# A change to a kernel

A Trainium2 kernel in raw Bass. Each change is traced through the code before it is run; then its result is given, and at the end why.

## The inputs

From the reference program:

~~~python
kernel_name = 'mk_recurrent_d1_jaxref_r4_f7f2bd'
_drawn_inputs = setup_inputs
def setup_inputs(seed: int=0):
    np.random.seed(seed)
    _w = jnp.asarray
    def _L0_attn_setup():
        import jax, jax.numpy as jnp
        import numpy as np
        B, S, HMODEL = (2, 1024, 512)
        NH, HD, K = (16, 128, 4)
        RMS_EPS = 1e-05
        L2_EPS = 1e-06
        def causal_conv_silu(x, w):
            Kw = w.shape[1]
            xp = jnp.pad(x, ((0, 0), (Kw - 1, 0), (0, 0)))
            out = sum((w[:, i] * xp[:, i:i + x.shape[1], :] for i in range(Kw)))
            return jax.nn.silu(out)
        def l2norm(x):
            return x * jax.lax.rsqrt(jnp.sum(x * x, axis=-1, keepdims=True) + L2_EPS)
        key = jax.random.key(seed)
        ks = jax.random.split(key, 10)
        def p(k, shape, std=0.02):
            return jax.random.normal(k, shape, jnp.float32) * std
        return {'x': jax.random.normal(ks[0], (B, S, HMODEL), jnp.float32), 'Wq': p(ks[1], (NH * HD, HMODEL)), 'Wk': p(ks[2], (NH * HD, HMODEL)), 'Wv': p(ks[3], (NH * HD, HMODEL)), 'Wb': p(ks[4], (NH, HMODEL)), 'Wo': p(ks[5], (HMODEL, NH * HD)), 'conv_q': p(ks[6], (NH * HD, K), 0.3), 'conv_k': p(ks[7], (NH * HD, K), 0.3), 'conv_v': p(ks[8], (NH * HD, K), 0.3), 'rms_w': jnp.ones((HD,), jnp.float32)}
    _L0_attn_in = _L0_attn_setup()
    def _L0_ffn_setup():
        import jax, jax.numpy as jnp
        import numpy as np
        DIM_IN = 512
        DIM_HIDDEN = 2048
        key = jax.random.key(seed)
        k_x, k_g, k_u, k_d = jax.random.split(key, 4)
        s_in = 1.0 / np.sqrt(DIM_IN)
        s_hid = 1.0 / np.sqrt(DIM_HIDDEN)
        x = jax.random.normal(k_x, (4, 512, DIM_IN), dtype=jnp.float32)
        w_gate = jax.random.uniform(k_g, (DIM_HIDDEN, DIM_IN), jnp.float32, -s_in, s_in)
        w_up = jax.random.uniform(k_u, (DIM_HIDDEN, DIM_IN), jnp.float32, -s_in, s_in)
        w_down = jax.random.uniform(k_d, (DIM_IN, DIM_HIDDEN), jnp.float32, -s_hid, s_hid)
        return {'x': x, 'w_gate': w_gate, 'w_up': w_up, 'w_down': w_down}
    _L0_ffn_in = _L0_ffn_setup()
    _d = {'L0_attn_x': _L0_attn_in['x'], 'L0_attn_Wq': _L0_attn_in['Wq'], 'L0_attn_Wk': _L0_attn_in['Wk'], 'L0_attn_Wv': _L0_attn_in['Wv'], 'L0_attn_Wb': _L0_attn_in['Wb'], 'L0_attn_Wo': _L0_attn_in['Wo'], 'L0_attn_conv_q': _L0_attn_in['conv_q'], 'L0_attn_conv_k': _L0_attn_in['conv_k'], 'L0_attn_conv_v': _L0_attn_in['conv_v'], 'L0_attn_rms_w': _L0_attn_in['rms_w'], 'L0_ffn_w_gate': _L0_ffn_in['w_gate'], 'L0_ffn_w_up': _L0_ffn_in['w_up'], 'L0_ffn_w_down': _L0_ffn_in['w_down']}
    _x0 = _d['L0_attn_x']
    _d['L0_attn_x'] = jax.random.normal(jax.random.fold_in(jax.random.key(seed), 1), (2, 1024, 512), dtype=_x0.dtype)
    del _x0
    return _d
def setup_inputs(seed=0):
    import zlib
    import numpy as np
    out = dict(_drawn_inputs(seed))
    spreads = {'L0_attn_rms_w': (1.0, 0.6)}
    factors = {'L0_attn_Wb': 4.337}
    for name, (base, spread) in spreads.items():
        noise = np.random.default_rng([zlib.crc32(name.encode()), seed]).standard_normal(out[name].shape)
        drawn = base * np.exp(spread * noise) if base else spread * noise
        out[name] = jnp.asarray(drawn.astype(out[name].dtype))
    for name, factor in factors.items():
        out[name] = (out[name] * factor).astype(out[name].dtype)
    return out
~~~

## The kernel

This version passes the check below. Parts that the changes do not touch are left out, as marked.

~~~python
from contextlib import ExitStack
import concourse.bass as bass
from concourse import mybir
F32 = mybir.dt.float32
F32R = mybir.dt.float32r
ALU = mybir.AluOpType
ACT = mybir.ActivationFunctionType
AX_X = mybir.AxisListType.X
P = 128
B, S, DM = 2, 1024, 512
NH, HD, KW = 16, 128, 4
DH = 2048
KT = DM // P
HG = 4
NG = NH // HG
BLK = 2 * P
NBLK = B * S // BLK
SPG = S // BLK
STEPS = NG * B * SPG
GROUPS = STEPS // SPG
# ... lines 21 to 27 stand in the diff
def causal_masks(nc, eng, done, ident, upper, upper_diag, below1, above1, level_masks):
    n = 0
    def keep(t, op, base, pattern, mult, fill=0.0):
# ... lines 31 to 52 left out
def phase_normalise(nc, ctx, x, wb, xT, const, sqrt_beta):
    NT = B * S // P
    with ExitStack() as own:
        sb = lambda name, shape, dt=F32: own.enter_context(nc.sbuf_tensor(name, shape, dt))
        sem = lambda name: ctx.enter_context(nc.semaphore(name))
        two = range(2)
# ... lines 59 to 188 left out
def phase_attention(nc, ctx, w, wo, rms, xT, part, const, sqrt_beta):
    with ExitStack() as own:
        sb = lambda name, shape, dt=F32: own.enter_context(nc.sbuf_tensor(name, shape, dt))
        sem = lambda name: ctx.enter_context(nc.semaphore(name))
        bank = lambda name, shape: own.enter_context(nc.psum_tensor(name, shape, F32))
# ... lines 194 to 198 left out
        wo_sb = sb("wo_sb", [P, HG, DM])
# ... lines 200 to 203 left out
        squares = [sb(f"squares{u}", [P, 2, BLK]) for u in range(2)]
        kT = sb("kT", [P, HG, BLK])
        vT = sb("vT", [P, HG, BLK])
        qT = [sb(f"qT{u}", [P, HG, BLK]) for u in range(2)]
        k_sum = sb("k_sum", [P, 2, HG])
        k_rsqrt = sb("k_rsqrt", [P, 2, HG])
        k_scale = sb("k_scale", [P, 2, HG])
        v_scale = sb("v_scale", [P, 2, HG])
        q_term = [sb(f"q_term{u}", [P, 2, HG]) for u in range(4)]
        two = range(2)
        k_nat = [[sb(f"k_nat{u}{x}", [P, HG, P]) for x in two] for u in two]
# ... lines 215 to 234 left out
        staged = [sb(f"staged{x}", [P, DM]) for x in two]
        power = sb("a_power", [P, 2 * HG])
# ... lines 237 to 243 stand in the diff
        x_loaded = [sem(f"x_loaded{u}") for u in two]
        w_loaded = [sem(f"w_loaded{u}") for u in two]
        w_hi_done, w_lo_done = sem("w_hi_done"), sem("w_lo_done")
        wo_loaded, rms_loaded = sem("wo_loaded"), sem("rms_loaded")
        stored = [sem(f"a_stored{x}") for x in two]
# ... lines 249 to 256 stand in the diff
        g_hi_done = [sem(f"g_hi_done{x}") for x in two]
        diag_done = [sem(f"diag_done{x}") for x in two]
        y_clear = [sem(f"y_clear{x}") for x in two]
        i_less_t = [sem(f"i_less_t{x}") for x in two]
        v_mm, v_done, p_mm, p_done = sem("v_mm"), sem("v_done"), sem("p_mm"), sem("p_done")
        ks_mm, resid_done, upd_mm, upd_done, state_mm, state_done, o_mm, o_done = (sem(n) for n in (
            "ks_mm", "resid_done", "upd_mm", "upd_done", "state_mm", "state_done", "o_mm", "o_done"))
        osq_done, osum_steps, ofac_done, onorm_done = (sem(n) for n in (
            "osq_done", "osum_steps", "ofac_done", "onorm_done"))
        turn_mm, turn_done, out_mm, out_done = (sem(n) for n in (
# ... lines 267 to 278 stand in the diff
            t = {"k": kT, "v": vT, "q": qT[u]}[KINDS[j]]
            return t[:, 2 * (j % 2):2 * (j % 2) + 2, :]
        def per_head(t, x):
            return t[:, x, :].unsqueeze(2).broadcast_to([P, HG, P])
# ... lines 283 to 286 left out
        def second_half(t, m):
            return t.rearrange("p h (b k j) -> p h b k j", k=2, j=m)[:, :, :, 1, :]
# ... lines 289 to 306 stand in the diff
                sp.dma_start(xb[c % 2][:].bitcast(F32), xT[(s // 4) % 2 * 4 + c])\
                    .then_inc(x_loaded[c % 2], 16)
# ... lines 309 to 314 left out
            load_x(1, 1)
            for j in range(2, PAIRS):
# ... lines 317 to 323 stand in the diff
                        sp.wait_ge(w_lo_done, PAIRS * grp + j - 1)
                        load_w(grp, j)
                next_group = A and not (isinstance(s, int) and not 0 <= s < STEPS - 2)
                if A and not (isinstance(s, int) and s + 2 >= STEPS):
                    if not (isinstance(s, int) and s < 0):
                        sp.wait_ge(proj_mm, PAIRS * (s + 1))
                        load_x(s + 2, (c + 2) % 4)
                if next_group and c == 2:
# ... lines 332 to 349 stand in the diff
        @block.tensor
        def _(pe):
            mm = nc.tensor.matmul
            pe.wait_ge(consts, 3)
            pe.wait_ge(ident_done, 1)
            def project(s, c, lo, hi):
                for n in range(lo, hi):
# ... lines 357 to 360 left out
                    if n % 24 == 0:
                        if j == 0:
                            pe.wait_ge(x_loaded[c % 2], 16 * ((s - c % 2) // 2 + 1))
                        pe.wait_ge(w_lo_done, PAIRS * (s // SPG) + j + 1)
                        if not (isinstance(s, int) and s == 0 and j < 2):
                            pe.wait_ge(raw_done, PAIRS * s + j - 1)
                    weights = (w_hi, w_hi, w_lo)[r]
                    last = mm(ps_a[u][:, t, :], weights[:, j, t, k, :], xb[c % 2][:, (0, 1, 0)[r], k, :],
# ... lines 369 to 411 stand in the diff
                           first_half(y[:], LEVELS[i])[:, h], start=True, stop=True)
                    for h in range(HG):
                        last = mm(out[:, 256 + 64 * h:320 + 64 * h], y[:, h, :],
                                  second_half(U_hi[x][:], LEVELS[i])[:, h], start=True, stop=True)
# ... lines 416 to 423 left out
                else:
                    for h in range(HG):
                        mm(out[:, h * P:(h + 1) * P], T_hi[x][:, h, :], ident_hi[:], start=True, stop=False)
                        last = mm(out[:, h * P:(h + 1) * P], R[x][:, h, :], G_hi[x][:, h, :],
                                  start=False, stop=True)
                last.then_inc(inv_mm[x], 1)
# ... lines 430 to 440 stand in the diff
            def scores(s, c, x):
                u = c % 2
                if x == 0:
                    pe.wait_ge(silu_done, PAIRS * s + 6)
# ... lines 445 to 451 stand in the diff
                last.then_inc(p_mm, 1)
            def scan_ks(r, c, x):
                u, n = c % 2, 2 * r + x
                if x == 0:
# ... lines 456 to 486 stand in the diff
                if x == 0:
                    pe.wait_ge(p_done, 2 * r + 2)
                for h in range(HG):
                    mm(ps_s[1][:, h, :], qT[u][:, h, x * P:(x + 1) * P], state[x][:, h, :],
# ... lines 491 to 559 stand in the diff
            act.wait_ge(rms_loaded, 16)
            def split_w(grp, j):
                act.wait_ge(w_loaded[j % 2], 16 * (PAIRS // 2 * grp + j // 2 + 1))
# ... lines 563 to 566 left out
            def copy_raw(s, c, j):
# ... lines 568 to 575 left out
                nc.scalar.activation(raw[j % 2][:, :, KW - 1:], ps_a[j % 2][:], ACT.Copy)\
                    .then_inc(raw_done, 1)
            def silu(s, c, j):
# ... lines 579 to 587 stand in the diff
                        act.wait_ge(o_mm, 2 * (s - 2) + 2)
                nc.scalar.activation(dest(j, c % 2), conv[j % 2][:], ACT.Silu).then_inc(silu_done, 1)
            def inverse(s, c, x, hop):
# ... lines 591 to 601 stand in the diff
                    return
# ... lines 603 to 617 stand in the diff
                                                 ACT.Copy, scale=-1.0)
# ... lines 619 to 624 stand in the diff
                if not (isinstance(r, int) and n == 0):
                    act.wait_ge(o_mm, n)
                nc.scalar.activation(upd[:], ps_s[1][:], ACT.Copy).then_inc(upd_done, 1)
# ... lines 628 to 633 left out
            def copy_turned(r, x):
                n = 2 * r + x
                act.wait_ge(turn_mm, n + 1)
                if not (isinstance(r, int) and n == 0):
                    act.wait_ge(out_mm, n)
                nc.scalar.activation(o_chn[:], ps_s[0][:], ACT.Copy, scale=rms_sb[:]).then_inc(turn_done, 1)
            def copy_out(r, x):
                n = 2 * r + x
                act.wait_ge(out_mm, n + 1)
                if not (isinstance(r, int) and r == 0):
                    act.wait_ge(stored[x], 16 * r)
                nc.scalar.activation(staged[x][:], ps_s[1][:].rearrange("p h d -> p (h d)"), ACT.Copy)\
# ... lines 646 to 673 stand in the diff
                        if A and hop == SILU[j]:
                            silu(s + 1, (c + 1) % 4, j)
                    if A and c in SPLIT_HI and hop in SPLIT_HI[c] and \
                            not (isinstance(s, int) and not 0 <= s < STEPS - 2):
                        split_w((s - c) // SPG + 1, SPLIT_HI[c][hop])
            run_slots(slot, act)
        @block.gpsimd
        def _(pool):
# ... lines 682 to 689 left out
            pool.wait_ge(consts, 3)
# ... lines 691 to 697 stand in the diff
                pool.wait_ge(inv_done[x], HOPS * s + RESIDUAL)
                if not (isinstance(s, int) and s < 2):
# ... lines 700 to 702 left out
            def diagonals(s, x):
                if not (isinstance(s, int) and s == 0):
                    pool.wait_ge(inv_mm[x], HOPS * s)
                for k, t in ((1, T_hi[x]), (0, U_hi[x])):
                    column = ident[:].rearrange("p (c k) -> p c k", k=2)[:, :, k]
                    last = nc.gpsimd.tensor_tensor(t[:].rearrange("p h (c k) -> p h c k", k=2)[:, :, :, k],
# ... lines 709 to 725 stand in the diff
                nc.gpsimd.tensor_tensor(o_fac[x][:], o_var[x][:], power[:, 0:HG], ALU.pow)\
                    .then_inc(ofac_done, 1)
                pool.wait_ge(ofac_done, n + 1)
                if not (isinstance(r, int) and n == 0):
                    pool.wait_ge(turn_mm, n)
                nc.gpsimd.tensor_tensor(o_work[:], o_raw[x][:],
                                        o_fac[x][:].unsqueeze(2).broadcast_to([P, HG, P]), ALU.mult)\
                    .then_inc(onorm_done, 1)
            def square_o(r, x):
                n = 2 * r + x
                pool.wait_ge(o_done, n + 1)
# ... lines 737 to 774 stand in the diff
            tt = nc.vector.tensor_tensor
            dve.wait_ge(zeros, 2)
            nc.vector.tensor_copy(ident_hi[:], ident[:]).then_inc(ident_done, 1)
            nc.vector.tensor_copy(state[0][:], state[0][:]).then_inc(state_done, 1)
# ... lines 779 to 786 left out
            def convolve(s, c, j, half):
# ... lines 788 to 797 left out
                for k in range(3 * half, 3 * half + 3):
# ... lines 799 to 801 left out
                    nc.vector.scalar_tensor_tensor(
                        conv[u][:, t, :], raw[u][:, t, i:i + BLK], taps[:, j, t, i:i + 1],
                        conv[u][:, t, :], ALU.mult, ALU.add).then_inc(conv_steps, 1)
                if half == 1:
                    nc.vector.tensor_copy(halo[:, j], raw[u][:, :, BLK:]).then_inc(conv_steps, 1)
            def inverse(s, c, x, hop):
# ... lines 808 to 820 stand in the diff
                                    for k in two)
                    for k, (part_k, mask) in enumerate(((below, below1), (above, above1))):
                        tt(part_k, ps.rearrange("p h (c k) -> p h c k", k=2)[:, :, :, k],
                           all_heads(mask, P // 2), ALU.mult).then_inc(base_steps[x], 1)
# ... lines 825 to 832 left out
                elif hop == RESIDUAL:
                    dve.wait_ge(i_less_t[x], s + 1)
                    tt(R[x][:].rearrange("p h t -> p (h t)"), U[u][x][:].rearrange("p h t -> p (h t)"), out[:],
                       ALU.subtract).then_inc(inv_done[x], 1)
                elif hop == RESIDUAL + 1:
# ... lines 838 to 845 stand in the diff
                    dve.wait_ge(y_clear[x], len(LEVELS) * s + i + 1)
# ... lines 847 to 853 stand in the diff
            def values(s, c, x):
# ... lines 855 to 860 stand in the diff
                if not (isinstance(s, int) and s < 2):
                    dve.wait_ge(o_mm, 2 * (s - 2) + x + 1)
                tt(pT[u][x][:], ps_vp[:], all_heads(upper_diag, P), ALU.mult).then_inc(p_done, 1)
# ... lines 864 to 881 left out
            def sum_o(r, c, x):
# ... lines 883 to 886 left out
                dve.wait_ge(qsum_read, r + 1)
                if not (isinstance(r, int) and r == 0):
                    dve.wait_ge(ofac_done, n - 1)
                nc.vector.scalar_tensor_tensor(o_var[x][:], o_sum[x][:], 1.0 / HD, q_term[c][:, x, :],
# ... lines 891 to 938 stand in the diff
            run_slots(slot, dve)
def phase_feed_forward(nc, ctx, x, wf, xT, part, out):
# ... lines 941 to 945 left out
    with ExitStack() as own:
        sb = lambda name, shape, dt=F32: own.enter_context(nc.sbuf_tensor(name, shape, dt))
        sem = lambda name: ctx.enter_context(nc.semaphore(name))
        bank = lambda name, shape: own.enter_context(nc.psum_tensor(name, shape, F32))
        two = range(2)
# ... lines 951 to 1137 left out
        part = nc.dram_tensor("part", (2 * STEPS, P, DM), F32, kind="Internal").ap()
        ident = sb("ident", [P, P])
# ... lines 1140 to 1144 left out
        sqrt_beta = sb("sqrt_beta", [P, NG, 2 * NBLK * HG])
# ... lines 1146 to 1165 left out
    wo = np.ascontiguousarray(a(L0_attn_Wo).reshape(DM, NG, HG, P).transpose(1, 3, 2, 0))
# ... lines 1167 to 1181 left out
~~~

## The check

Each version is built for the chip and then run in the instruction-level simulator with its race detector on. The run must end, and the outputs must be finite and agree with the reference within bounds. A version can fail by a data race, a semaphore race, a deadlock, NaN or inf, wrong values, a read of memory that it has not written, or a refusal by the build. The simulator fills memory that was never written with NaN and refuses most reads of bytes that still belong to an earlier tile. The race detector takes semaphore waits and drains, with what follows from them, as order. Queue order serves between TensorE's matmuls and transposes, except in the row-tile case below; on another engine it does not order a compute instruction's write after an earlier compute instruction's read, whatever the distance. It also counts as data races, when nothing orders them, two engines on one PSUM bank and 32-partition quadrant, reads included; two matmuls from different row tiles of one tiling mode into one bank and quadrant; and two Pool instructions in which different Q7 cores both read or both write the same 16 partitions, the cores being counted from each operand's start partition. A wait on an engine's compute instruction covers its earlier compute instructions. Most reads of SBUF or PSUM bytes last written under another tensor's name are refused, padding included.

## Change 1, to the kernel above

~~~diff
--- before.py
+++ after.py
@@ -21,7 +21,7 @@
 PAIRS = 3 * HG // 2
 WPAIR = 2 * (KT * P + KW)
 LEVELS = [2, 4, 8, 16, 32, 64]
-RESIDUAL = 3 + 2 * len(LEVELS)
+RESIDUAL = 2 + 2 * len(LEVELS)
 HOPS = RESIDUAL + 3
 AHEAD, DMA_AHEAD = 2, 16
 LN_EPS, RMS_EPS, L2_EPS = 1e-5, 1e-5, 1e-6
@@ -237,7 +237,7 @@
         ones = sb("a_ones", [P, 1])
         zero = sb("a_zero", [P, HG])
         ps_a = [bank(f"ps_a{u}", [P, 2, BLK]) for u in two]
-        ps_sum = bank("ps_sum", [P, 2, 2, HG])
+        ps_sum = bank("ps_sum", [P, 2, HG])
         ps_inv = [bank(f"ps_inv{x}", [P, 512]) for x in two]
         ps_vp = bank("ps_vp", [P, HG, P])
         ps_s = [bank(f"ps_s{u}", [P, HG, P]) for u in two]
@@ -249,8 +249,9 @@
         consts, zeros, ident_done = sem("a_consts"), sem("a_zeros"), sem("a_ident_done")
         proj_mm, raw_done, conv_steps, silu_done = (sem(n) for n in (
             "proj_mm", "raw_done", "conv_steps", "silu_done"))
-        sq_done, ksum_mm, qsum_mm, ksum_read, qsum_read, kpow_done, kscale_ready = (sem(n) for n in (
-            "sq_done", "ksum_mm", "qsum_mm", "ksum_read", "qsum_read", "kpow_done", "kscale_ready"))
+        k_turned, k_raw_done, k_squared, k_summed, kpow_done, kscale_ready, k_scaled = (sem(n) for n in (
+            "k_turned", "k_raw_done", "k_squared", "k_summed", "kpow_done", "kscale_ready", "k_scaled"))
+        q_squared, qsum_mm, qsum_read = sem("q_squared"), sem("qsum_mm"), sem("qsum_read")
         inv_mm = [sem(f"inv_mm{x}") for x in two]
         inv_done = [sem(f"inv_done{x}") for x in two]
         base_steps = [sem(f"base_steps{x}") for x in two]
@@ -267,12 +268,12 @@
             "turn_mm", "turn_done", "out_mm", "out_done"))
         block = own.enter_context(nc.Block())
         ident, upper, upper_diag, below1, above1, level_masks = const["masks"]
-        PROJECT = [22, 0, 6, 7, 0, 0, 7, 20, 7, 0, 14, 15, 14, 0, 14, 18, 0, 0]
-        RAW = [3, 8, 11, 12, 15, 16]
-        CONV_A, CONV_B = RAW, [4, 9, 12, 13, 16, 17]
-        SILU = [5, 10, 13, 14, 17, 17]
-        SPLIT_HI = {2: {7: 0, 10: 1}, 3: {0: 2, 3: 3, 6: 4, 9: 5}}
-        SPLIT_LO = {2: {8: 0, 11: 1}, 3: {1: 2, 4: 3, 7: 4, 10: 5}}
+        PROJECT = [12, 0, 0, 0, 24, 8, 24, 8, 0, 16, 20, 12, 0, 16, 4, 0, 0]
+        RAW = [5, 7, 8, 11, 12, 15]
+        CONV_A, CONV_B = RAW, [6, 8, 9, 12, 13, 16]
+        SILU = [7, 9, 10, 13, 14, 16]
+        SPLIT_HI = {2: {8: 0, 10: 1}, 3: {0: 2, 3: 3, 6: 4, 9: 5}}
+        SPLIT_LO = {2: {9: 0, 11: 1}, 3: {1: 2, 4: 3, 7: 4, 10: 5}}
         CONV_STEPS = 2 * KW
         KINDS = "kkvvqq"
         def dest(j, u):
@@ -289,18 +290,15 @@
         def packed(t, m):
             return t.rearrange("p (h b j) -> p h b j", h=HG, j=m)
         def run_slots(emit, eng):
-            emit(-1, 3, True, False, False, False)
-            emit(0, 0, True, True, False, False)
-            emit(1, 1, True, True, True, False)
+            emit(-1, 3, True, False, False)
+            emit(0, 0, True, True, False)
+            emit(1, 1, True, True, True)
             with eng.Fori(0, GROUPS - 1) as g:
                 for c in (2, 3, 4, 5):
-                    emit(4 * g + c, c % 4, True, True, True, True)
-            emit(STEPS - 2, 2, True, True, True, True)
-            emit(STEPS - 1, 3, False, True, True, True)
-            emit(STEPS, 0, False, False, True, True)
-            emit(STEPS + 1, 1, False, False, False, True)
-        def group_of(s, c):
-            return (s - c) // SPG
+                    emit(4 * g + c, c % 4, True, True, True)
+            emit(STEPS - 2, 2, True, True, True)
+            emit(STEPS - 1, 3, False, True, True)
+            emit(STEPS, 0, False, False, True)
         @block.sync
         def _(sp):
             def load_x(s, c):
@@ -317,7 +315,7 @@
                 sp.wait_ge(w_lo_done, j - 1)
                 load_w(0, j)
             sp.dma_start(wo_sb[:], wo[0]).then_inc(wo_loaded, 16)
-            def slot(s, c, A, INV, SCAN, POST):
+            def slot(s, c, A, INV, SCAN):
                 def load_more(pairs):
                     grp = (s - c) // SPG + 1
                     for j in pairs:
@@ -332,18 +330,17 @@
                     load_more((0, 1))
                 if next_group and c == 3:
                     load_more((3,))
-                if POST:
-                    sp.wait_ge(out_done, 2 * (s - 2) + 2)
-                    sp.dma_start(part[2 * (s - 2) + 1], staged[1][:]).then_inc(stored[1], 16)
-                    if c == 1 and not (isinstance(s, int) and s > STEPS - 1):
-                        sp.dma_start(wo_sb[:], wo[(s // SPG) // 2]).then_inc(wo_loaded, 16)
+                if c == 1 and SCAN and not (isinstance(s, int) and s < 4):
+                    sp.wait_ge(out_mm, 2 * (s - 1))
+                    sp.dma_start(wo_sb[:], wo[(s // SPG) // 2]).then_inc(wo_loaded, 16)
                 if next_group and c == 2:
                     load_more((2,))
                 if next_group and c == 3:
                     load_more((4, 5))
                 if SCAN:
-                    sp.wait_ge(out_done, 2 * (s - 1) + 1)
-                    sp.dma_start(part[2 * (s - 1)], staged[0][:]).then_inc(stored[0], 16)
+                    for x in two:
+                        sp.wait_ge(out_done, 2 * (s - 1) + x + 1)
+                        sp.dma_start(part[2 * (s - 1) + x], staged[x][:]).then_inc(stored[x], 16)
             run_slots(slot, sp)
             for x in two:
                 sp.wait_ge(stored[x], 16 * STEPS)
@@ -369,43 +366,48 @@
                               start=(k == 0 and r == 0), stop=(k == KT - 1 and r == 2))
                     if n % 24 == 23:
                         last.then_inc(proj_mm, 1)
-            def sum_squares(q, s, i, first):
-                n = 4 * s + 2 * q + i
-                pe.wait_ge(sq_done, n + 1)
-                if i == 0 and not first:
-                    pe.wait_ge(ksum_read if q else qsum_read, s + 1 if q else s)
+            def sum_squares(s, i):
+                pe.wait_ge(q_squared, 2 * s + i + 1)
+                if i == 0 and not (isinstance(s, int) and s == 0):
+                    pe.wait_ge(qsum_read, s)
                 for t in range(2):
                     for x in two:
-                        last = mm(ps_sum[:, q, x, 2 * i + t:2 * i + t + 1],
+                        last = mm(ps_sum[:, x, 2 * i + t:2 * i + t + 1],
                                   squares[i][:, t, x * P:(x + 1) * P], ones[:], start=True, stop=True)
-                last.then_inc(qsum_mm if q else ksum_mm, 1)
+                last.then_inc(qsum_mm, 1)
+            def turn_k(s, c, x):
+                if x == 0:
+                    pe.wait_ge(silu_done, PAIRS * s + 2)
+                    if not (isinstance(s, int) and s == 0):
+                        pe.wait_ge(p_done, 2 * s)
+                else:
+                    pe.wait_ge(k_raw_done, 2 * s + 1)
+                for h in range(HG):
+                    last = nc.tensor.transpose(ps_vp[:, h, :], kT[:, h, x * P:(x + 1) * P], ident[:])
+                last.then_inc(k_turned, 1)
             def inverse(s, c, x, hop):
                 u = c % 2
                 out = ps_inv[x]
                 if not (isinstance(s, int) and s == 0 and hop == 0):
                     pe.wait_ge(inv_done[x], HOPS * s + hop)
                 if hop == 0:
-                    pe.wait_ge(silu_done, PAIRS * s + 2)
-                    for h in range(HG):
-                        last = nc.tensor.transpose(out[:, h * P:(h + 1) * P],
-                                                   kT[:, h, x * P:(x + 1) * P], ident[:])
-                elif hop == 1:
+                    pe.wait_ge(k_scaled, 2 * s + x + 1)
                     for h in range(HG):
                         last = nc.tensor.transpose(out[:, h * P:(h + 1) * P], k_nat[u][x][:, h, :], ident[:])
-                elif hop == 2:
+                elif hop == 1:
                     for h in range(HG):
                         last = mm(out[:, h * P:(h + 1) * P], k_chn[u][x][:, h, :], k_chn[u][x][:, h, :],
                                   start=True, stop=True)
-                elif hop < RESIDUAL and hop % 2 == 1:
-                    i = (hop - 3) // 2
-                    if hop == 3:
+                elif hop < RESIDUAL and hop % 2 == 0:
+                    i = (hop - 2) // 2
+                    if hop == 2:
                         pe.wait_ge(g_hi_done[x], s + 1)
                         pe.wait_ge(diag_done[x], s + 1)
                     for h in range(HG):
                         last = mm(out[:, 64 * h:64 * h + 64], G_hi[x][:, h, :],
                                   first_half(T_hi[x][:], LEVELS[i])[:, h], start=True, stop=True)
                 elif hop < RESIDUAL:
-                    i = (hop - 3) // 2
+                    i = (hop - 2) // 2
                     y = Y[x][i % 2]
                     for h in range(HG):
                         mm(out[:, 64 * h:64 * h + 64], U_hi[x][:, h, :],
@@ -430,11 +432,10 @@
             def values(s, c, x):
                 if x == 0:
                     pe.wait_ge(silu_done, PAIRS * s + 4)
-                if x == 1 or not (isinstance(s, int) and s == 0):
-                    if x:
-                        pe.wait_ge(v_done, 2 * s + 1)
-                    else:
-                        pe.wait_ge(p_done, 2 * s)
+                if x:
+                    pe.wait_ge(v_done, 2 * s + 1)
+                else:
+                    pe.wait_ge(k_raw_done, 2 * s + 2)
                 for h in range(HG):
                     last = nc.tensor.transpose(ps_vp[:, h, :], vT[:, h, x * P:(x + 1) * P], ident[:])
                 last.then_inc(v_mm, 1)
@@ -445,7 +446,7 @@
                     pe.wait_ge(v_done, 2 * s + 2)
                 else:
                     pe.wait_ge(p_done, 2 * s + 1)
-                pe.wait_ge(inv_done[x], HOPS * s + 2)
+                pe.wait_ge(inv_done[x], HOPS * s + 1)
                 for h in range(HG):
                     last = mm(ps_vp[:, h, :], k_chn[u][x][:, h, :], qT[u][:, h, x * P:(x + 1) * P],
                               start=True, stop=True)
@@ -456,31 +457,24 @@
                     for y in two:
                         pe.wait_ge(inv_done[y], HOPS * (r + 1))
                 pe.wait_ge(state_done, n + 1)
-                if not (isinstance(r, int) and r == 0 and x == 0):
-                    if x == 0:
-                        pe.wait_ge(turn_done, 2 * r - 1)
+                if x == 0 and not (isinstance(r, int) and r == 0):
+                    pe.wait_ge(turn_done, 2 * r)
                 for h in range(HG):
                     last = mm(ps_s[0][:, h, :], k_chn[u][x][:, h, :], state[x][:, h, :], start=True, stop=True)
                 last.then_inc(ks_mm, 1)
             def scan_upd(r, c, x):
                 u, n = c % 2, 2 * r + x
                 pe.wait_ge(resid_done, n + 1)
-                if x == 0:
-                    if not (isinstance(r, int) and r == 0):
-                        pe.wait_ge(out_done, 2 * r - 1)
-                else:
-                    if isinstance(r, int) and r == 0:
-                        pe.wait_ge(o_done, n)
-                    else:
-                        pe.wait_ge(out_done, 2 * r)
+                if x == 1:
+                    pe.wait_ge(o_done, n)
+                elif not (isinstance(r, int) and r == 0):
+                    pe.wait_ge(out_done, 2 * r)
                 for h in range(HG):
                     last = mm(ps_s[1][:, h, :], U[u][x][:, h, :], resid[:, h, :], start=True, stop=True)
                 last.then_inc(upd_mm, 1)
             def scan_state_out(r, c, x):
                 u, n = c % 2, 2 * r + x
                 pe.wait_ge(upd_done, n + 1)
-                if x == 0 and not (isinstance(r, int) and r == 0):
-                    pe.wait_ge(turn_done, 2 * r)
                 for h in range(HG):
                     last = mm(ps_s[0][:, h, :], k_nat[u][x][:, h, :], upd[:, h, :], start=True, stop=True)
                 last.then_inc(state_mm, 1)
@@ -491,69 +485,66 @@
                        start=True, stop=False)
                     last = mm(ps_s[1][:, h, :], pT[u][x][:, h, :], upd[:, h, :], start=False, stop=True)
                 last.then_inc(o_mm, 1)
-            def turn(r, c, x, next_scan):
+            def turn(r, x):
                 n = 2 * r + x
                 pe.wait_ge(onorm_done, n + 1)
                 if x == 0:
-                    pe.wait_ge(state_done, n + 3)
-                elif next_scan:
-                    pe.wait_ge(resid_done, n + 2)
+                    pe.wait_ge(state_done, 2 * r + 3)
                 else:
                     pe.wait_ge(turn_done, n)
                 for h in range(HG):
                     last = nc.tensor.transpose(ps_s[0][:, h, :], o_work[:, h, :], ident[:])
                 last.then_inc(turn_mm, 1)
-            def project_out(r, c, x, next_scan):
+            def project_out(r, x, heads):
                 n = 2 * r + x
-                pe.wait_ge(turn_done, n + 1)
-                pe.wait_ge(wo_loaded, 16 * (r // SPG + 1))
-                if x == 0:
-                    pe.wait_ge(o_done, n + 2)
-                elif next_scan:
-                    pe.wait_ge(o_done, n + 2)
-                else:
-                    pe.wait_ge(out_done, n)
-                for h in range(HG):
+                if heads[0] == 0:
+                    pe.wait_ge(turn_done, n + 1)
+                    pe.wait_ge(wo_loaded, 16 * (r // SPG + 1))
+                    if x == 0:
+                        pe.wait_ge(o_done, n + 2)
+                    else:
+                        pe.wait_ge(out_done, n)
+                for h in heads:
                     last = mm(ps_s[1][:].rearrange("p h d -> p (h d)"), o_chn[:, h, :], wo_sb[:, h, :],
                               start=(h == 0), stop=(h == HG - 1))
-                last.then_inc(out_mm, 1)
-            def slot(s, c, A, INV, SCAN, POST):
+                if heads[-1] == HG - 1:
+                    last.then_inc(out_mm, 1)
+            def slot(s, c, A, INV, SCAN):
                 for hop in range(HOPS):
                     if INV:
                         for x in two:
                             inverse(s, c, x, hop)
                     r, rc = s - 1, (c - 1) % 4
-                    if SCAN and hop == 1:
+                    if SCAN and hop == 0:
                         scan_ks(r, rc, 0)
+                    if INV and hop in (0, 1):
+                        values(s, c, hop)
                     if INV and hop in (1, 2):
-                        values(s, c, hop - 1)
-                    if INV and hop == 2:
-                        for i in range(2):
-                            sum_squares(1, s, i, False)
-                    if POST and hop == 2:
-                        turn(s - 2, (c - 2) % 4, 1, SCAN)
+                        sum_squares(s, hop - 1)
+                    if SCAN and hop == 2:
+                        scan_upd(r, rc, 0)
+                    if INV and hop in (2, 3):
+                        scores(s, c, hop - 2)
                     if SCAN and hop == 3:
-                        scan_upd(r, rc, 0)
-                    if INV and hop in (3, 4):
-                        scores(s, c, hop - 3)
-                    if SCAN and hop == 4:
                         scan_state_out(r, rc, 0)
-                    if POST and hop == 5:
-                        project_out(s - 2, (c - 2) % 4, 1, SCAN)
-                    if SCAN and hop == 6:
+                    if SCAN and hop == 5:
                         scan_ks(r, rc, 1)
+                    if SCAN and hop == 7:
+                        scan_upd(r, rc, 1)
                     if SCAN and hop == 8:
-                        scan_upd(r, rc, 1)
-                    if SCAN and hop == 9:
                         scan_state_out(r, rc, 1)
-                    if SCAN and hop == 11:
-                        turn(r, rc, 0, True)
-                    if SCAN and hop == 13:
-                        project_out(r, rc, 0, True)
+                    if SCAN and hop == 10:
+                        turn(r, 0)
+                    if SCAN and hop == 12:
+                        project_out(r, 0, (0, 1, 2, 3))
+                    if SCAN and hop == 14:
+                        turn(r, 1)
+                    if SCAN and hop in (15, 16):
+                        project_out(r, 1, ((0, 1), (2, 3))[hop - 15])
+                    if A and hop in (10, 11):
+                        turn_k(s + 1, (c + 1) % 4, hop - 10)
                     if A:
                         project(s + 1, (c + 1) % 4, sum(PROJECT[:hop]), sum(PROJECT[:hop + 1]))
-                    if A and hop in (7, 12):
-                        sum_squares(0, s + 1, (hop - 7) // 5, isinstance(s, int) and s == -1)
             run_slots(slot, pe)
         @block.scalar
         def _(act):
@@ -579,9 +570,7 @@
                 act.wait_ge(conv_steps, CONV_STEPS * (PAIRS * s + j + 1) - 1)
                 if not (isinstance(s, int) and s == 0):
                     if KINDS[j] == "k":
-                        for x in two:
-                            act.wait_ge(inv_mm[x], HOPS * (s - 1) + 1)
-                        act.wait_ge(sq_done, 4 * (s - 1) + 2)
+                        act.wait_ge(k_turned, 2 * (s - 1) + 2)
                     elif KINDS[j] == "v":
                         act.wait_ge(v_mm, 2 * (s - 1) + 2)
                     elif not (isinstance(s, int) and s < 2):
@@ -591,11 +580,11 @@
                 u = c % 2
                 out = ps_inv[x]
                 act.wait_ge(inv_mm[x], HOPS * s + hop + 1)
-                if hop == 1:
+                if hop == 0:
                     if not (isinstance(s, int) and s < 2):
                         act.wait_ge(ks_mm, 2 * (s - 2) + x + 1)
                     last = nc.scalar.activation(k_chn[u][x][:].rearrange("p h t -> p (h t)"), out[:], ACT.Copy)
-                elif hop == 2:
+                elif hop == 1:
                     act.wait_ge(base_steps[x], 3 * s + 3)
                     nc.scalar.activation(G_hi[x][:].rearrange("p h t -> p (h t)"), out[:], ACT.Copy)\
                         .then_inc(g_hi_done[x], 1)
@@ -603,15 +592,15 @@
                 elif hop == HOPS - 1:
                     last = nc.scalar.activation(U[u][x][:].rearrange("p h t -> p (h t)"), out[:], ACT.Copy)
                 else:
-                    i = (hop - 3) // 2
+                    i = (hop - 2) // 2
                     m, y = LEVELS[i], Y[x][i % 2]
                     ps = [out[:, k:k + 256].rearrange("p (h b j) -> p h b j", h=HG, j=m) for k in (0, 256)]
-                    if hop % 2 == 1:
+                    if hop % 2 == 0:
                         act.wait_ge(y_clear[x], len(LEVELS) * s + i + 1)
                     for b in range(P // (2 * m)):
                         first = slice(2 * m * b, 2 * m * b + m)
                         second = slice(2 * m * b + m, 2 * m * (b + 1))
-                        if hop % 2 == 1:
+                        if hop % 2 == 0:
                             last = nc.scalar.activation(y[second, :, first], ps[0][second, :, b, :], ACT.Copy)
                         else:
                             nc.scalar.activation(T_hi[x][second, :, first], ps[0][second, :, b, :],
@@ -619,6 +608,11 @@
                             last = nc.scalar.activation(U_hi[x][first, :, second], ps[1][first, :, b, :],
                                                         ACT.Copy, scale=-1.0)
                 last.then_inc(inv_done[x], 1)
+            def copy_k(s, c, x):
+                act.wait_ge(k_turned, 2 * s + x + 1)
+                if not (isinstance(s, int) and s < 2):
+                    act.wait_ge(state_mm, 2 * (s - 2) + x + 1)
+                nc.scalar.activation(k_nat[c % 2][x][:], ps_vp[:], ACT.Copy).then_inc(k_raw_done, 1)
             def copy_upd(r, x):
                 n = 2 * r + x
                 act.wait_ge(upd_mm, n + 1)
@@ -646,28 +640,30 @@
                     .then_inc(out_done, 1)
             for j in range(PAIRS):
                 split_w(0, j)
-            def slot(s, c, A, INV, SCAN, POST):
+            def slot(s, c, A, INV, SCAN):
                 for hop in range(HOPS):
-                    if INV and hop in (1, 2, 11, 12, 13, 14, HOPS - 1):
+                    if INV and hop in (0, 1, 10, 11, 12, 13, HOPS - 1):
                         for x in two:
                             inverse(s, c, x, hop)
                     r = s - 1
-                    if POST and hop == 2:
-                        copy_turned(s - 2, 1)
+                    if SCAN and hop == 2:
+                        copy_upd(r, 0)
                     if SCAN and hop == 3:
-                        copy_upd(r, 0)
-                    if SCAN and hop == 4:
                         copy_o(r, 0)
-                    if POST and hop == 5:
-                        copy_out(s - 2, 1)
+                    if SCAN and hop == 7:
+                        copy_upd(r, 1)
                     if SCAN and hop == 8:
-                        copy_upd(r, 1)
-                    if SCAN and hop == 9:
                         copy_o(r, 1)
-                    if SCAN and hop == 11:
+                    if SCAN and hop == 10:
                         copy_turned(r, 0)
-                    if SCAN and hop == 13:
+                    if SCAN and hop == 12:
                         copy_out(r, 0)
+                    if SCAN and hop == 14:
+                        copy_turned(r, 1)
+                    if SCAN and hop == 16:
+                        copy_out(r, 1)
+                    if A and hop in (10, 11):
+                        copy_k(s + 1, (c + 1) % 4, hop - 10)
                     for j in range(PAIRS):
                         if A and hop == RAW[j]:
                             copy_raw(s + 1, (c + 1) % 4, j)
@@ -691,7 +687,7 @@
             def clear_y(s, x, i):
                 m = LEVELS[(i + 2) % len(LEVELS)]
                 none = zero[:].unsqueeze(2).unsqueeze(3).broadcast_to([P, HG, P // (2 * m), m])
-                pool.wait_ge(inv_mm[x], HOPS * s + 5 + 2 * i)
+                pool.wait_ge(inv_mm[x], HOPS * s + 4 + 2 * i)
                 nc.gpsimd.tensor_tensor(second_half(Y[x][i % 2][:], m), none, none, ALU.add)\
                     .then_inc(y_clear[x], 1)
             def ident_less_t(s, c, x):
@@ -709,17 +705,18 @@
                                                    column.unsqueeze(1).broadcast_to([P, HG, P // 2]),
                                                    zero[:].unsqueeze(2).broadcast_to([P, HG, P // 2]), ALU.add)
                 last.then_inc(diag_done[x], 1)
-            def square(s, c, i):
-                j = (0, 1, 4, 5)[i]
-                n = 4 * s + i
-                pool.wait_ge(silu_done, PAIRS * s + j + 1)
-                if i < 2:
-                    if not (isinstance(s, int) and s == 0):
-                        pool.wait_ge(qsum_mm, 2 * (s - 1) + i + 1)
-                else:
-                    pool.wait_ge(ksum_mm, 2 * s + i - 1)
-                src = dest(j, c % 2)
-                nc.gpsimd.tensor_tensor(squares[i % 2][:], src, src, ALU.mult).then_inc(sq_done, 1)
+            def square_k(s, c, x):
+                pool.wait_ge(k_raw_done, 2 * s + x + 1)
+                if not (isinstance(s, int) and s == 0):
+                    pool.wait_ge(qsum_mm, 2 * (s - 1) + x + 1)
+                src = k_nat[c % 2][x][:].rearrange("p h d -> p (h d)")
+                nc.gpsimd.tensor_tensor(squares[x][:].rearrange("p t d -> p (t d)"), src, src, ALU.mult)\
+                    .then_inc(k_squared, 1)
+            def square_q(s, c, i):
+                pool.wait_ge(silu_done, PAIRS * s + 5 + i)
+                pool.wait_ge(k_summed, 3 * s + i + 1)
+                src = dest(4 + i, c % 2)
+                nc.gpsimd.tensor_tensor(squares[i][:], src, src, ALU.mult).then_inc(q_squared, 1)
             def norm_o(r, c, x):
                 n = 2 * r + x
                 pool.wait_ge(osum_steps, 2 * n + 2)
@@ -737,38 +734,37 @@
                 if not (isinstance(r, int) and n == 0):
                     pool.wait_ge(turn_mm, n)
                 nc.gpsimd.tensor_tensor(o_work[:], o_raw[x][:], o_raw[x][:], ALU.mult).then_inc(osq_done, 1)
-            def slot(s, c, A, INV, SCAN, POST):
+            def slot(s, c, A, INV, SCAN):
                 for hop in range(HOPS):
                     r = s - 1
                     if INV and hop == 0:
                         for x in two:
                             diagonals(s, x)
-                    if INV and hop >= 4 and hop % 2 == 0 and hop < RESIDUAL:
+                    if INV and hop % 2 == 1 and 3 <= hop < RESIDUAL:
                         for x in two:
-                            clear_y(s, x, (hop - 4) // 2)
+                            clear_y(s, x, (hop - 3) // 2)
                     if INV and hop == RESIDUAL:
                         for x in two:
                             ident_less_t(s, c, x)
-                    if POST and hop == 1:
-                        norm_o(s - 2, (c - 2) % 4, 1)
-                    if SCAN and hop == 5:
+                    if SCAN and hop == 4:
                         square_o(r, 0)
-                    if SCAN and hop == 7:
+                    if SCAN and hop == 6:
                         norm_o(r, (c - 1) % 4, 0)
-                    if A and hop in (6, 11):
-                        square(s + 1, (c + 1) % 4, (hop - 6) // 5)
+                    if SCAN and hop == 11:
+                        square_o(r, 1)
+                    if A and hop in (11, 12):
+                        square_k(s + 1, (c + 1) % 4, hop - 11)
+                    if SCAN and hop == 13:
+                        norm_o(r, (c - 1) % 4, 1)
                     if A and hop == 14:
-                        pool.wait_ge(ksum_read, s + 2)
+                        pool.wait_ge(k_summed, 3 * (s + 1) + 3)
                         if not (isinstance(s, int) and s < 0):
                             pool.wait_ge(kscale_ready, 2 * (s + 1))
                         nc.gpsimd.tensor_tensor(k_rsqrt[:].rearrange("p x h -> p (x h)"),
                                                 k_sum[:].rearrange("p x h -> p (x h)"), power[:],
                                                 ALU.pow).then_inc(kpow_done, 1)
-                    if SCAN and hop == 13:
-                        square_o(r, 1)
-                    if A and hop == 17:
-                        for i in (2, 3):
-                            square(s + 1, (c + 1) % 4, i)
+                    if A and hop in (15, 16):
+                        square_q(s + 1, (c + 1) % 4, hop - 15)
             run_slots(slot, pool)
         @block.vector
         def _(dve):
@@ -808,13 +804,7 @@
                 u = c % 2
                 out = ps_inv[x]
                 dve.wait_ge(inv_mm[x], HOPS * s + hop + 1)
-                if hop == 0:
-                    dve.wait_ge(kscale_ready, 2 * (s + 1))
-                    if not (isinstance(s, int) and s < 2):
-                        dve.wait_ge(state_mm, 2 * (s - 2) + x + 1)
-                    tt(k_nat[u][x][:], out[:].rearrange("p (h d) -> p h d", h=HG), per_head(k_scale, x),
-                       ALU.mult).then_inc(inv_done[x], 1)
-                elif hop == 2:
+                if hop == 1:
                     n = 3 * s
                     ps = out[:].rearrange("p (h t) -> p h t", h=HG)
                     below, above = (R[x][:].rearrange("p h (k c) -> p h k c", k=2)[:, :, k]
@@ -838,8 +828,8 @@
                     tt(G_hi[x][:].rearrange("p h t -> p (h t)"),
                        U_hi[x][:].bitcast(F32).rearrange("p h t -> p (h t)"), out[:], ALU.add)\
                         .then_inc(inv_done[x], 1)
-                elif hop % 2 == 1:
-                    i = (hop - 3) // 2
+                elif hop % 2 == 0:
+                    i = (hop - 2) // 2
                     m = LEVELS[i]
                     mask = level_masks[m][:].rearrange("p (b j) -> p b j", j=m)\
                         .unsqueeze(1).broadcast_to([P, HG, P // (2 * m), m])
@@ -847,7 +837,7 @@
                     tt(first_half(Y[x][i % 2][:], m), packed(out[:, 0:256], m), mask, ALU.mult)\
                         .then_inc(inv_done[x], 1)
                 else:
-                    m = LEVELS[(hop - 3) // 2]
+                    m = LEVELS[(hop - 2) // 2]
                     T, U2 = first_half(T_hi[x][:], m), second_half(U_hi[x][:], m)
                     tt(T, T.bitcast(F32), packed(out[:, 0:256], m), ALU.subtract)
                     tt(U2, U2.bitcast(F32), packed(out[:, 256:512], m), ALU.subtract).then_inc(inv_done[x], 1)
@@ -855,6 +845,26 @@
                 u = c % 2
                 dve.wait_ge(v_mm, 2 * s + x + 1)
                 tt(v_nat[u][x][:], ps_vp[:], per_head(v_scale, x), ALU.mult).then_inc(v_done, 1)
+            def sum_k(s, x):
+                dve.wait_ge(k_squared, 2 * s + x + 1)
+                if x == 0 and not (isinstance(s, int) and s == 0):
+                    dve.wait_ge(kpow_done, s)
+                nc.vector.reduce_sum(k_sum[:, x], squares[x][:].rearrange("p t (a d) -> p (t a) d", d=HD), AX_X)\
+                    .then_inc(k_summed, 1)
+                if x == 1:
+                    dve.wait_ge(k_summed, 3 * s + 2)
+                    nc.vector.tensor_scalar(k_sum[:], k_sum[:], L2_EPS, None, ALU.add).then_inc(k_summed, 1)
+            def scale_k(s, c):
+                dve.wait_ge(kpow_done, s + 1)
+                root = sqrt_beta[:].rearrange("p g t -> p (g t)")[:, bass.ds(8 * s, 8)]
+                tt(k_scale[:].rearrange("p x h -> p (x h)"), k_rsqrt[:].rearrange("p x h -> p (x h)"), root,
+                   ALU.mult).then_inc(kscale_ready, 1)
+                nc.vector.tensor_copy(v_scale[:].rearrange("p x h -> p (x h)"), root).then_inc(kscale_ready, 1)
+                dve.wait_ge(kscale_ready, 2 * (s + 1))
+                for x in two:
+                    k = k_nat[c % 2][x][:]
+                    dve.wait_ge(k_squared, 2 * s + x + 1)
+                    tt(k, k, per_head(k_scale, x), ALU.mult).then_inc(k_scaled, 1)
             def scores(s, c, x):
                 u = c % 2
                 dve.wait_ge(p_mm, 2 * s + x + 1)
@@ -891,48 +901,38 @@
                                                ALU.mult, ALU.add).then_inc(osum_steps, 1)
             for j in range(PAIRS):
                 split_w(0, j)
-            def slot(s, c, A, INV, SCAN, POST):
+            def slot(s, c, A, INV, SCAN):
                 for hop in range(HOPS):
                     r, rc = s - 1, (c - 1) % 4
-                    if INV and (hop in (0, RESIDUAL, RESIDUAL + 1) or 2 <= hop <= 10):
+                    if INV and (hop in (RESIDUAL, RESIDUAL + 1) or 1 <= hop <= 9):
                         for x in two:
                             inverse(s, c, x, hop)
-                    if SCAN and hop == 1:
+                    if SCAN and hop == 0:
                         residual(r, rc, 0)
-                    if INV and hop in (1, 2):
-                        values(s, c, hop - 1)
-                    if INV and hop == 3:
+                    if INV and hop in (0, 1):
+                        values(s, c, hop)
+                    if INV and hop == 2:
                         dve.wait_ge(qsum_mm, 2 * s + 2)
-                        nc.vector.tensor_scalar(q_term[c][:], ps_sum[:, 1], L2_EPS, HD * RMS_EPS,
+                        nc.vector.tensor_scalar(q_term[c][:], ps_sum[:], L2_EPS, HD * RMS_EPS,
                                                 ALU.add, ALU.mult).then_inc(qsum_read, 1)
-                    if INV and hop in (3, 4):
-                        scores(s, c, hop - 3)
-                    if SCAN and hop == 4:
+                    if INV and hop in (2, 3):
+                        scores(s, c, hop - 2)
+                    if SCAN and hop == 3:
                         new_state(r, rc, 0)
-                    if SCAN and hop == 6:
+                    if SCAN and hop == 5:
                         residual(r, rc, 1)
                         sum_o(r, rc, 0)
-                    if SCAN and hop == 9:
+                    if SCAN and hop == 8:
                         new_state(r, rc, 1)
-                    if SCAN and hop == 14:
+                    if SCAN and hop == 12:
                         sum_o(r, rc, 1)
                     for half, hops in ((1, CONV_B), (0, CONV_A)):
                         if A and hop in hops:
                             convolve(s + 1, (c + 1) % 4, hops.index(hop), half)
-                    if A and hop == 13:
-                        dve.wait_ge(ksum_mm, 2 * (s + 1) + 2)
-                        if not (isinstance(s, int) and s < 0):
-                            dve.wait_ge(kpow_done, s + 1)
-                        nc.vector.tensor_scalar(k_sum[:], ps_sum[:, 0], L2_EPS, None, ALU.add)\
-                            .then_inc(ksum_read, 1)
-                    if A and hop == 15:
-                        dve.wait_ge(kpow_done, s + 2)
-                        root = sqrt_beta[:].rearrange("p g t -> p (g t)")[:, bass.ds(8 * (s + 1), 8)]
-                        tt(k_scale[:].rearrange("p x h -> p (x h)"),
-                           k_rsqrt[:].rearrange("p x h -> p (x h)"), root, ALU.mult)\
-                            .then_inc(kscale_ready, 1)
-                        nc.vector.tensor_copy(v_scale[:].rearrange("p x h -> p (x h)"), root)\
-                            .then_inc(kscale_ready, 1)
+                    if A and hop in (12, 13):
+                        sum_k(s + 1, hop - 12)
+                    if A and hop == 16:
+                        scale_k(s + 1, (c + 1) % 4)
                     if A and c in SPLIT_LO and hop in SPLIT_LO[c] and \
                             not (isinstance(s, int) and not 0 <= s < STEPS - 2):
                         split_w((s - c) // SPG + 1, SPLIT_LO[c][hop])
~~~

### Trace

**Step 1. The diff in order.**
- Constants: `RESIDUAL` 15 to 14, `HOPS` 18 to 17. `ps_sum` loses its k half.
- Semaphores: `sq_done`, `ksum_mm`, `ksum_read` go. `k_turned`, `k_raw_done`, `k_squared`, `k_summed`, `k_scaled`, `q_squared` come.
- New schedules PROJECT, RAW, CONV, SILU, SPLIT. The POST stage goes, so step r finishes in slot r+1.
- Sync: the `wo` load now waits on `out_mm`, and both stores sit in one slot.
- Tensor: `turn_k` into `ps_vp`, `sum_squares` for q only, inverse hops shifted by one, scan waits changed, `project_out` split by heads.
- Scalar: `copy_k` to `k_nat`, silu waits `k_turned`, hops shifted.
- Pool: `square_k`, `square_q`, `clear_y` shifted, pow waits `k_summed`.
- Vector: `sum_k`, `scale_k`, hops shifted.

**Step 2. Hop numbering.** Levels use hops 2 to 13. `i = (hop - 2) // 2` gives 0 at hops 2 and 3, and 5 at hops 12 and 13. Vector takes hops 1 to 9, 14 and 15; Scalar takes 0, 1, 10 to 13 and 16. Every hop has an owner. At levels 4 and 5 Scalar's partition slices start at multiples of 32. `clear_y` waits `HOPS * s + 4 + 2 * i`, the count after hop 3+2i, the last read of that Y. Pool issues it at hop 3+2i. Numbering is consistent.

**Step 3. Projection.** Do the counts reach 144? 12+24+8+24+8+16+20+12+16+4 = 144 = 6·24. Pairs end at hops 4, 6, 7, 10, 11, 14, against RAW 5, 7, 8, 11, 12, 15. Pair 3 starts at n=72 in hop 7 and waits for raw of pair 1, which Scalar copies in hop 7 after `copy_upd(r,1)` and silu of pair 0. `copy_upd` needs `scan_upd(r,1)`, issued ahead of project in hop 7; silu 0 needs the hop 6 convolution. Pair 5 starts in hop 11 and waits for raw 3, behind `copy_k(…,1)`, whose `turn_k` precedes project in hop 11. No cycle.

**Step 4. k through `ps_vp`.** `turn_k(s+1,0)` waits `silu_done` for two k pairs (hops 7 and 9) and `p_done, 2 * (s+1)`, both scores of step s, read at hops 2 and 3. `turn_k(…,1)` waits `k_raw_done, 2 * s + 1`. `values(s,0)` waits `k_raw_done, 2 * s + 2`. Thus Vector's and Scalar's reads of the bank both precede the next TensorE write. The silu of the next k waits `k_turned` at both halves, and nothing else reads `kT` now.

**Step 5. `k_nat` reuse.** `copy_k(s,x)` writes `k_nat[s%2][x]`. The last reader is `scan_state_out(s-2,x)`, covered by `state_mm, 2 * (s - 2) + x + 1`. For s=2, copied in slot 1, that count comes from r=0 at hops 3 and 8, ahead of hops 10 and 11. The older transposes are earlier on TensorE and covered too. Pool's read is followed by `scale_k`'s wait on `k_squared`, and TensorE waits `k_scaled, 2 * s + x + 1` before transposing. The in-place product has identical input and output patterns.

**Step 6. `squares`.** `square_k(s,x)` waits `qsum_mm, 2 * (s - 1) + x + 1`, the TensorE read of the earlier q squares. `square_q(s,i)` waits `k_summed, 3 * s + i + 1`, Vector's reduce of the same index. Shapes: 512 elements as (h d) become (t a) d with d=128, so the reduce gives [P,4] in head order, as `k_sum[:, x]` wants.

**Step 7. Small Vector buffers.** Is `k_sum` overwritten while Pool reads it? `sum_k(s,0)` waits `kpow_done, s`, the prior pow. The epsilon add waits `k_summed, 3 * s + 2`, and pow for s+1 waits `3 * (s + 1) + 3`. `k_rsqrt` is guarded by `kscale_ready, 2 * (s + 1)`. Inside `scale_k`, `k_scale` is read after a wait on its own increment, so the Trainium skill's warning on same-engine read-after-write (VectorE page) is met. Its next overwrite follows Vector's hop 1 wait on `inv_mm`, behind TensorE's wait on `k_scaled`. `v_scale` is ordered through `v_done`, then `p_mm`.

**Step 8. `ps_sum`.** `sum_squares(s,0)` waits `qsum_read, s`; Vector waits `qsum_mm, 2 * s + 2`. With x, 2i+t all eight columns are written before `ps_sum[:]` is read.

**Step 9. `ps_s` without POST.** For bank 0, `scan_ks(r,0)` waits `turn_done, 2 * r`; the state matmul follows the residual through `resid_done` and `upd_done`; `turn(r,0)` waits `state_done, 2 * r + 3`, one initial plus both updates of r; `turn(r,1)` waits `turn_done, 2r+1`. For bank 1, `scan_upd(r,0)` waits `out_done, 2 * r`, `scan_upd(r,1)` waits `o_done, 2r+1`, `project_out` waits `o_done, 2r+2` then `out_done, 2r+1`. Between hops 15 and 16 the half-finished output group sees no other write to bank 1, and `start` is set at head 0 only. By the PSUM page of the Trainium skill its written-bits stay intact.

**Step 10. Deadlock through the tail.** Scalar hop 3 `copy_o(r,0)` → Pool hop 4 square → Vector hop 5 sum (after `residual(r,1)`) → Pool hop 6 norm → TensorE hop 10 turn → Pool hop 11 square of x=1 → Vector hop 12 sum → Pool hop 13 norm → hop 14 turn → hops 15 and 16 output → Scalar hop 16. For k: copies at 10 and 11, Pool 11 and 12, Vector 12 and 13, pow 14, scale 16, transpose in the next hop 0. Vector hop 12 needs Pool hop 11, which needs `k_raw_done` from Scalar hop 10 and TensorE hop 11. All edges run forward.

**Step 11. Sync and end slots.** At s=5 `wo` is reloaded after `out_mm, 8`, all outputs of r=0..3; r=4 asks `wo_loaded` 32, which is load two. s=29 gives load eight for r=28. Slots -1..32 cover every scan r=0..31, and both stores total `16 * STEPS`. Weight splits: pair 0's hi at c=2 hop 8 follows its projection end at hop 4; loads 4 and 5 wait splits at hops 1 and 4 of c=3, ahead of their use at hops 10 and 11. No circular wait with the stores.

**Step 12. Unseen lines.** The bodies of `convolve`, `residual`, `copy_o` and the start of `sum_o` are left out; whether one still names a removed semaphore cannot be read.

**Step 13. Weighing.** No fault stands in the printed lines. The riskiest new access is Vector's in-place scaling of `k_nat` after Scalar's copy and Pool's square, closed by `dve.wait_ge(k_squared, 2 * s + x + 1)` before and `pe.wait_ge(k_scaled, 2 * s + x + 1)` after. The forecast is a pass, with the residual doubt on the left-out waits.

Verdict before the run: it passes the check (chance of passing: 84 in 100).

### Result

The version passed the check.

## Why change 1 passed

A near version deadlocked:

~~~text
DeadlockException: Deadlock detected!
simulate(): machine quiescent with 44 timeline(s) still parked — deadlock:
  core 0 I-465: parked on SemWait { wait: SyncWait { sync_type: semaphore, id: 146, ant_name: Some("proj_mm"), wait_mode: sem_ge_imm, wait_value: Some(6), wait_reg: None }, receive_overhead_ns: 0 }
  core 0 I-5207: parked on SemWait { wait: SyncWait { sync_type: semaphore, id: 150, ant_name: Some("k_turned"), wait_mode: sem_ge_imm, wait_value: Some(2), wait_reg: None }, receive_overhead_ns: 8 }
[cut]
~~~

From that version to this one:

~~~diff
--- before.py
+++ after.py
@@ -542,8 +542,8 @@
                     if SCAN and hop in (15, 16):
                         project_out(r, 1, ((0, 1), (2, 3))[hop - 15])
+                    if A and hop in (10, 11):
+                        turn_k(s + 1, (c + 1) % 4, hop - 10)
                     if A:
                         project(s + 1, (c + 1) % 4, sum(PROJECT[:hop]), sum(PROJECT[:hop + 1]))
-                    if A and hop in (10, 11):
-                        turn_k(s + 1, (c + 1) % 4, hop - 10)
             run_slots(slot, pe)
         @block.scalar
~~~

The tightest place is hop 11 on TensorE. By `PROJECT`, 112 matmuls are issued through hop 10 and 124 through hop 11, so pair 5 (n = 120) starts in hop 11. There it waits `pe.wait_ge(raw_done, PAIRS * s + j - 1)`, which for step 0 is 4, the raw copy of pair 3. `RAW[3]` is 11, and in Scalar's hop 11 `copy_k(s + 1, (c + 1) % 4, hop - 10)` stands ahead of `copy_raw`. For x = 1 it waits `act.wait_ge(k_turned, 2 * s + x + 1)`, which is 2.

In this version `turn_k` is issued before `project` in the hop, so that count comes without the projection. In the near version it follows `project`: TensorE waits for raw 4, Scalar for turn 2, and neither moves. The message prints I-5207 parked on `k_turned` at 2, likely `copy_k(0,1)`, and I-465 on `proj_mm` at 6, likely the sync engine's `load_x` behind an unfinished step 0. TensorE's own parked wait is in the cut part. The rule is in the code: each engine's queue runs in order, so a wait must not stand ahead of the instruction that feeds it. The other reuse orders hold on the waits in steps 4 to 9.

On a chip. No chip run of this version is shown, and a pass in the simulator leaves that open.

The trace in hindsight. The forecast was right. Step 3 decided it: "Pair 5 starts in hop 11 and waits for raw 3, behind `copy_k(…,1)`, whose turn_k precedes project in hop 11" is exactly the ring that the near version closes. The recount agrees: pair ends fall at hops 4, 6, 7, 10, 11 and 14. Step 13 ranked the in-place scaling of `k_nat` above this place; its two waits do hold. Step 12 left open whether an unprinted body names a removed semaphore; the pass settles that for the build.

To carry over. When work moves to a new hop in a statically ordered pipeline, follow each wait inside that hop on both engines, and check that the producer is issued ahead of any wait whose release sits behind its consumer.
